# A change to a kernel

A Trainium2 kernel in raw Bass. Each change is traced through the code before it is run; then its result is given, and at the end why.

## The inputs

The reference program's inputs, by name, type and shape:

~~~text
x: float32 [4, 256, 128]
ctx_1024: float32 [4, 1601, 128]
L0_xattn_Wq: float32 [128, 128]
L0_xattn_bq: float32 [128]
L0_xattn_Wk: float32 [128, 128]
L0_xattn_bk: float32 [128]
L0_xattn_Wv: float32 [128, 128]
L0_xattn_bv: float32 [128]
L0_xattn_Wo: float32 [128, 128]
L0_xattn_bo: float32 [128]
L0_ffn_Wr: float32 [8, 128]
L0_ffn_W1: float32 [8, 128, 512]
L0_ffn_b1: float32 [8, 512]
L0_ffn_Wo: float32 [512, 128]
L0_ffn_bo: float32 [128]
L0_ffn_gamma: float32 [128]
L0_ffn_beta: float32 [128]
~~~

## The kernel

This version passes the check below. Parts that the changes do not touch are left out, as marked.

~~~python
from contextlib import ExitStack
import numpy as np
import concourse.bass as bass
from concourse import mybir
F32 = mybir.dt.float32
BF16 = mybir.dt.bfloat16
I32 = mybir.dt.int32
ALU = mybir.AluOpType
ACT = mybir.ActivationFunctionType
AX = mybir.AxisListType
P = 128
B, L, D = 4, 256, 128
NK = 1601
H, DH = 16, 8
TOPK = NK // 2
NI, NE = 512, 8
KC = 13
KR = NK - (KC - 1) * P
QT = L // P
G = 2 * QT
NG = B * H * QT // G
NT = B * H * QT
RING = 4
CUT = 1024
PART = DH * 3
NSEG = 8
SEG = NK // NSEG
NV = 24
AIM = 10
SHIFT = 2.0
SLOPE = 1.0 / (2 * NK * 0.4)
STIFF = 150.0
BISECT = 48
BIG = 1e30
QSCALE = float(1.0 / np.sqrt(DH))
def build(nc, x, ctx, ctxT, WqT, bq, WkT, bk, WvT, bv, WoT, bo, WrT, W1, b1, Wf, bf, gamma, beta,
          ident_in, blocks_in, heads_in, ranks_in, firsts_in, out):
    with ExitStack() as es:
        def sb(name, shape, dt=F32):
            return es.enter_context(nc.sbuf_tensor(name, shape, dt))
        def sem(name):
            return es.enter_context(nc.semaphore(name))
        k_parts = nc.dram_tensor("k_parts", [B * H * PART, NK], BF16).ap()
        q_parts = [nc.dram_tensor(f"q_parts{g}", [B * H * PART, L], BF16).ap() for g in range(3)]
        heads_T = nc.dram_tensor("heads_T", [B * H * DH, L], F32).ap()
        S = sb("S", [P, RING * G * NK])
        y = sb("y", [P, NK])
        E = [sb(f"E{i}", [P, NK]) for i in range(2)]
        signs = sb("signs", [P, G, NK], mybir.dt.int8)
        kst = sb("kst", [P, 4, NK], BF16)
        qst = sb("qst", [P, 4, L], BF16)
        PT = [sb(f"PT{i}", [P, KC, L]) for i in range(2)]
# ... lines 53 to 55 left out
        cand = sb("cand", [P, G, NSEG * 8])
        cand2 = sb("cand2", [P, G, NSEG * 8])
        top = sb("top", [P, G, NV])
        hit = sb("hit", [P, G, NV - 1])
        pick = sb("pick", [P, G, NV - 1])
        trial = sb("trial", [P, G])
# ... lines 62 to 68 left out
        mx = sb("mx", [P, G, 2])
        shift = sb("shift", [P, NT])
        unit = sb("unit", [P, NT])
        nthr = sb("nthr", [P, NT])
        thr = sb("thr", [P, NT])
        nmax = sb("nmax", [P, NT])
        sgn = sb("sgn", [P, NT])
        fprev = sb("fprev", [P, NT])
        step_c = sb("step_c", [P, NT])
        ratio = sb("ratio", [P, NT])
        Z = sb("Z", [P, NT])
        c_aim = sb("c_aim", [P, G])
        c_one = sb("c_one", [P, G])
        c_stiff = sb("c_stiff", [P, G])
        c_neg = sb("c_neg", [P, G])
        g_wait, a_wait = sb("g_wait", [P, G]), sb("a_wait", [P, 1])
        g_f = sb("g_f", [P, G])
        g_df = sb("g_df", [P, G])
        g_num = sb("g_num", [P, G])
        g_old = sb("g_old", [P, G])
        g_den = sb("g_den", [P, G])
        g_r = sb("g_r", [P, G])
        g_e = sb("g_e", [P, G])
        lo, hi, mid, cnt, keep, w0, w1, w2 = (sb(n, [P, 1]) for n in ("lo", "hi", "mid", "cnt", "keep", "w0", "w1", "w2"))
        ident = sb("ident", [P, P])
        heads1 = sb("heads1", [P, H])
        ranks = sb("ranks", [P, NV - 1])
        firsts = sb("firsts", [P, NE])
        ones = sb("ones", [P, 1])
        wo = sb("wo", [P, D])
        wr = sb("wr", [P, NE])
# ... lines 100 to 102 left out
        ps = es.enter_context(nc.psum_tensor("ps", [P, 8, 512], F32))
        psf = ps[:].rearrange("p a b -> p (a b)")
        used = [0]
        def carve(n, dt=F32):
            a = S[:, used[0]:used[0] + n]
            used[0] += n
            if dt == BF16:
                a = a.bitcast(BF16)
            return a
# ... lines 112 to 169 left out
        s_stk = sem("s_stk")
        s_sc = sem("s_sc")
        s_ev = sem("s_ev")
        s_nm = sem("s_nm")
        s_cnt = [sem(f"s_cnt{i}") for i in range(4)]
        s_thr = [sem(f"s_thr{i}") for i in range(4)]
# ... lines 176 to 194 left out
        NCONST = 17
        NPE, NDV, NAC = 9, 10, 4
        EPE, EDV, EAC = 14, 19, 8
        def S_at(slot, k, a=0, n=NK):
            return S[:, bass.ds((slot * G + k) * NK + a, n)]
        def col(t, n=1):
            return bass.ds(t, n)
        def steps(eng, run):
            for s in range(4):
                run(s, [s >= i for i in range(5)])
            with eng.Fori(4, NG) as s:
                run(s, [True] * 5)
            for s in range(NG, NG + 4):
                run(s, [s - i < NG for i in range(5)])
        block = es.enter_context(nc.Block())
        @block.sync
        def _(sp):
            consts = [(ident, ident_in), (blocks, blocks_in), (heads1, heads_in), (ranks, ranks_in), (firsts, firsts_in),
                      (wq, WqT), (wk, WkT), (wv, WvT), (wo, WoT), (wr, WrT),
                      (bqc, bq.rearrange("(p a) -> p a", a=1)), (bkc, bk.rearrange("(p a) -> p a", a=1))]
            for dst, src in consts:
                sp.dma_start(dst[:, :], src).then_inc(s_const, 16)
            for dst, src in ((bvb, bv), (bob, bo), (bfb, bf), (gab, gamma), (beb, beta)):
                sp.dma_start(dst[:, :], src.rearrange("(a d) -> a d", a=1).broadcast_to([P, D])).then_inc(s_const, 16)
            sp.wait_ge(s_cset, 1)
            full = (KC - 1) * P
            with sp.Fori(0, B) as b:
                sp.wait_ge(s_pdve, b * NDV)
                sp.dma_start(cT, ctxT[bass.ds(b * D, D), :]).then_inc(s_pin, 16)
                sp.dma_start(cx[:, 0:KC - 1, 0:D],
                             ctx[bass.ds(b * NK, full), :].rearrange("(c p) d -> p c d", p=P)).then_inc(s_pin, 16)
                sp.dma_start(cx[0:KR, KC - 1, 0:D], ctx[bass.ds(b * NK + full, KR), :]).then_inc(s_pin, 16)
                sp.dma_start(xin, x[bass.ds(b * L, L), :].rearrange("(t p) d -> p t d", p=P)).then_inc(s_pin, 16)
                sp.wait_ge(s_pdve, b * NDV + 5)
                for g in range(3):
                    dst = q_parts[g][bass.ds(b * H * PART, H * PART), :].rearrange("(r j) q -> r j q", j=3)
                    for j in range(3):
                        sp.dma_start(dst[:, j, :], qp[g]).then_inc(s_pout, 16)
                sp.wait_ge(s_pdve, b * NDV + 10)
                dst = k_parts[bass.ds(b * H * PART, H * PART), :].rearrange("(r j) k -> r j k", j=3)
                for j in range(3):
                    sp.dma_start(dst[:, j, :], kp[j]).then_inc(s_pout, 16)
            sp.wait_ge(s_pout, B * 12 * 16)
            def run(s, on):
                if on[0]:
                    if not isinstance(s, int) or s >= 1:
                        sp.wait_ge(s_stk, 96 * s)
                    if not isinstance(s, int) or s >= 2:
                        sp.wait_ge(s_sc, 2 * G * (s - 1))
                    slot = s % 2 * 2
                    for g in range(3):
                        sp.dma_start(kst[32 * g:32 * g + PART, bass.ds(slot, 2), :],
                                     k_parts[bass.ds(s * 2 * PART, 2 * PART), :]
                                     .rearrange("(a r) k -> r a k", a=2)).then_inc(s_stk, 16)
                        sp.dma_start(qst[32 * g:32 * g + PART, bass.ds(slot, 2), :],
                                     q_parts[g][bass.ds(s * 2 * PART, 2 * PART), :]
                                     .rearrange("(a r) k -> r a k", a=2)).then_inc(s_stk, 16)
                if on[4]:
                    sp.wait_ge(s_ao, 2 * (s - 4) + 2)
                    sp.dma_start(heads_T[bass.ds((s - 4) * 2 * DH + DH, DH), :], osb[1][:]).then_inc(s_aw[1], 16)
                if on[3]:
                    sp.wait_ge(s_ao, 2 * (s - 3) + 1)
                    sp.dma_start(heads_T[bass.ds((s - 3) * 2 * DH, DH), :], osb[0][:]).then_inc(s_aw[0], 16)
            steps(sp, run)
            sp.wait_ge(s_p, NT)
            sp.wait_ge(s_exp, NT)
            sp.dma_start(w1s, W1.rearrange("e d n -> d e n")).then_inc(s_ew, 16)
            sp.dma_start(wfs, Wf.rearrange("(c p) d -> p c d", p=P)).then_inc(s_ew, 16)
            sp.dma_start(b1s[0:NE, :], b1).then_inc(s_ew, 16)
            sp.wait_ge(s_aw[0], 16 * NG)
            sp.wait_ge(s_aw[1], 16 * NG)
            with sp.Fori(0, B * QT) as n:
                sp.wait_ge(s_edve, n * EDV)
                sp.dma_start(ecT, heads_T[bass.ds(n // QT * D, D), bass.ds(n % QT * P, P)]).then_inc(s_ein, 16)
                sp.dma_start(ex, x[bass.ds(n * P, P), :]).then_inc(s_ein, 16)
                sp.wait_ge(s_edve, n * EDV + EDV)
                sp.dma_start(out[bass.ds(n * P, P), :], eout).then_inc(s_out, 16)
            sp.wait_ge(s_out, 16 * B * QT)
        @block.gpsimd
        def _(pool):
# ... lines 275 to 279 left out
            pool.memset(cx[:, :, D:D + 1], 1.0)
            pool.memset(c_aim[:], float(NK - 2 * (TOPK - AIM)))
            pool.memset(c_one[:], 1.0)
            pool.memset(c_stiff[:], STIFF)
            pool.memset(c_neg[:], -1.0)
            pool.memset(ratio[:], 1.0)
            pool.drain().then_inc(s_cset, 1)
            def correct(g, r):
                c = col(g * G, G)
                pool.wait_ge(s_cnt[r], G * (g + 1))
                pool.tensor_tensor(g_wait[:], c_one[:], c_one[:], ALU.mult)
                pool.tensor_tensor(g_f[:], sgn[:, c], c_aim[:], ALU.add)
                if r > 0:
                    pool.drain()
                    pool.tensor_tensor(g_df[:], fprev[:, c], g_f[:], ALU.subtract)
                    pool.tensor_tensor(g_old[:], ratio[:, c], c_stiff[:], ALU.mult)
                    pool.drain()
                    pool.tensor_tensor(g_num[:], step_c[:, c], g_df[:], ALU.mult)
                    pool.tensor_tensor(g_den[:], g_df[:], g_df[:], ALU.mult)
                    pool.drain()
                    pool.tensor_tensor(g_num[:], g_num[:], g_old[:], ALU.add)
                    pool.tensor_tensor(g_den[:], g_den[:], c_stiff[:], ALU.add)
                    pool.drain()
                    pool.tensor_tensor(g_den[:], g_den[:], c_neg[:], ALU.pow)
                    pool.drain()
                    pool.tensor_tensor(g_r[:], g_num[:], g_den[:], ALU.mult)
                    pool.drain()
                    pool.tensor_scalar(g_r[:], g_r[:], 0.4, 2.2, ALU.max, ALU.min)
                    pool.drain()
                    pool.tensor_tensor(ratio[:, c], g_r[:], c_one[:], ALU.mult)
                pool.drain()
                pool.tensor_tensor(step_c[:, c], g_f[:], ratio[:, c], ALU.mult)
                pool.tensor_tensor(fprev[:, c], g_f[:], c_one[:], ALU.mult)
                pool.drain()
                pool.tensor_tensor(g_e[:], step_c[:, c], unit[:, c], ALU.mult)
                pool.drain()
                pool.tensor_tensor(nthr[:, c], nthr[:, c], g_e[:], ALU.subtract).then_inc(s_thr[r + 1], 1)
            def lay_v(g, a):
                if not isinstance(g, int) or g >= 1:
                    pool.wait_ge(s_av, 2 * g - 1 + a)
                pool.tensor_copy(vst[a][:, 0:KC - 1, :],
                                 V_all[:, 0:KC - 1, bass.ds(g * 2 * DH + a * DH, DH)])
                pool.tensor_copy(vst[a][0:KR, KC - 1, :],
                                 V_all[0:KR, KC - 1, bass.ds(g * 2 * DH + a * DH, DH)]).then_inc(s_vst, 1)
            pool.wait_ge(s_pdve, B * NDV)
            def run(s, on):
                if on[3]:
                    lay_v(s - 3, 0)
                if on[1]:
                    correct(s - 1, 0)
                if on[3]:
                    lay_v(s - 3, 1)
                if on[1]:
                    correct(s - 1, 1)
                    correct(s - 1, 2)
            steps(pool, run)
        @block.scalar
        def _(act):
            with act.Fori(0, B) as b:
                act.wait_ge(s_pst, b + 1)
                act.activation(rstd, agg[:, :, 1], ACT.Sqrt, bias=eps5[:]).then_inc(s_pact, 1)
                act.wait_ge(s_pdve, b * NDV)
                act.wait_ge(s_ppe, b * NPE + 2)
                act.activation(kf, psf[:, 0:NK], ACT.Identity, bias=bkc[:]).then_inc(s_pact, 1)
                act.wait_ge(s_ppe, b * NPE + 4)
                act.activation(xnT, ps[:, 4, 0:L], ACT.Copy).then_inc(s_pact, 1)
                act.wait_ge(s_pdve, b * NDV + 8)
                act.activation(sig, var, ACT.Sqrt).then_inc(s_pact, 1)
            act.wait_ge(s_pdve, B * NDV)
            def count(g, r, k):
                t = g * G + k
                if r == 0:
                    if k == 0 and (not isinstance(g, int) or g >= 1):
                        act.wait_ge(s_cnt[3], G * g)
                    act.wait_ge(s_ev, 2 * G * g + 2 * k + 2)
                elif k == 0:
                    act.wait_ge(s_thr[r], g + 1)
                    act.activation(a_wait[:], ones[:], ACT.Copy)
                act.activation(signs[:, k, :], S_at(g % RING, k), ACT.Sign, bias=nthr[:, col(t)],
                               accum_out=sgn[:, col(t)]).then_inc(s_cnt[r], 1)
            def copy_a(g, k):
                act.wait_ge(s_ta, g * G + k + 1)
                if k % 2 == 0 and (not isinstance(g, int) or g >= 1):
                    act.wait_ge(s_av, 2 * g - 1 + k // 2)
                for i in range(2):
                    ins = act.activation(PT[k // 2][:, 4 * i:4 * i + 4, k % 2 * P:k % 2 * P + P],
                                         ps[:, 4 + i, :].rearrange("p (c q) -> p c q", c=4), ACT.Copy)
                ins.then_inc(s_ca, 1)
            def head_out(g, a):
                act.wait_ge(s_av, 2 * g + a + 1)
                if not isinstance(g, int) or g >= 1:
                    act.wait_ge(s_aw[a], 16 * g)
                act.activation(osb[a][:], ps[0:DH, 6, 0:L], ACT.Copy).then_inc(s_ao, 1)
            def run(s, on):
                for k in range(G):
                    if on[3]:
                        t = (s - 3) * G + k
                        if k == 0:
                            act.wait_ge(s_sel, s - 2)
                        if k >= 2 or not isinstance(s, int) or s > 3:
                            act.wait_ge(s_tb, t - 1)
                        act.activation(E[k % 2][:], S_at((s - 3) % RING, k), ACT.Exp,
                                       bias=nmax[:, col(t)]).then_inc(s_exp, 1)
                    if k > 0 and on[3]:
                        copy_a(s - 3, k - 1)
                    if k == 0 and on[4]:
                        copy_a(s - 4, G - 1)
                    if k == 2 and on[4]:
                        head_out(s - 4, 1)
                    if on[1]:
                        for kk in range(G):
                            count(s - 1, k, kk)
                    if k == 3 and on[3]:
                        head_out(s - 3, 0)
            steps(act, run)
            with act.Fori(0, B * QT) as n:
                act.wait_ge(s_epe, n * EPE + 2)
                act.activation(ecnT, ps[:, 1, 0:P], ACT.Copy).then_inc(s_eact, 1)
                act.wait_ge(s_edve, n * EDV + 4)
                act.activation(ers, eag[:, 1:2], ACT.Sqrt, bias=eps5[:]).then_inc(s_eact, 1)
                act.wait_ge(s_epe, n * EPE + 4)
                act.activation(exnT, ps[:, 3, 0:P], ACT.Copy).then_inc(s_eact, 1)
                act.wait_ge(s_epe, n * EPE + 6)
                act.activation(eoneT[0:NE, :], ps[0:NE, 1, 0:P], ACT.Copy).then_inc(s_eact, 1)
                act.wait_ge(s_epe, n * EPE + 7)
                act.activation(eacc, ps[:, 2, :], ACT.Copy).then_inc(s_eact, 1)
                act.wait_ge(s_edve, n * EDV + 16)
                act.activation(egel, eacc, ACT.Gelu).then_inc(s_eact, 1)
                act.wait_ge(s_epe, n * EPE + 12)
                act.activation(egT, ps[:, 1, :], ACT.Copy).then_inc(s_eact, 1)
                act.wait_ge(s_edve, n * EDV + 18)
                act.activation(ers, eag[:, 1:2], ACT.Sqrt, bias=eps12[:]).then_inc(s_eact, 1)
        @block.tensor
        def _(pe):
            pe.wait_ge(s_const, 16 * NCONST)
            pe.wait_ge(s_cset, 1)
            with pe.Fori(0, B) as b:
# ... lines 417 to 420 left out
                for c in range(KC):
                    m = P if c < KC - 1 else KR
                    mm = pe.matmul(vps[0:m, c, :], cT[:, c * P:c * P + m], wv, start=True, stop=True)
                mm.then_inc(s_ppe, 1)
                for c in range(4):
                    n = min(512, NK - 512 * c)
                    mm = pe.matmul(ps[:, c, 0:n], wk, cT[:, 512 * c:512 * c + n], start=True, stop=True)
                mm.then_inc(s_ppe, 1)
                pe.wait_ge(s_pdve, b * NDV + 2)
                for c in range(KC):
                    m = P if c < KC - 1 else KR
                    mm = pe.matmul(ps[:, 6, 0:D + 1], cx[0:m, c, 0:D], cx[0:m, c, :],
                                   start=(c == 0), stop=(c == KC - 1))
                mm.then_inc(s_ppe, 1)
                for t in range(QT):
                    mm = pe.transpose(ps[:, 4, t * P:t * P + P], xn[:, t, :], ident[:])
                mm.then_inc(s_ppe, 1)
                pe.wait_ge(s_pdve, b * NDV + 3)
                pe.matmul(ps[:, 7, 0:D], gram[:, 0:D], wk, start=True, stop=True)
                pe.matmul(ps[0:1, 7, D:2 * D], gram[:, D:D + 1], wk, start=True, stop=True)
                pe.matmul(ps[:, 7, 2 * D:2 * D + 1], wk, gram[:, D:D + 1],
                          start=True, stop=True).then_inc(s_ppe, 1)
                pe.wait_ge(s_pact, b * NAC + 3)
                pe.matmul(ps[:, 5, 0:L], wq, xnT, start=True, stop=True).then_inc(s_ppe, 1)
                pe.wait_ge(s_pdve, b * NDV + 4)
                pe.matmul(ps[:, 6, 0:D], wk, t1, start=True, stop=False)
                pe.matmul(ps[:, 6, 0:D], krow[0:1, :], nkrow[0:1, :],
                          start=False, stop=True).then_inc(s_ppe, 1)
                pe.wait_ge(s_pdve, b * NDV + 6)
                pe.matmul(ps[:, 4, 0:L], cov, qf, start=True, stop=True).then_inc(s_ppe, 1)
                pe.wait_ge(s_pdve, b * NDV + 7)
                for t in range(QT):
                    pe.matmul(ps[:, 7, t * 32:t * 32 + H], zq[:, t * P:t * P + P], heads1[:], start=True, stop=True)
                    mm = pe.matmul(ps[:, 7, t * 32 + H:t * 32 + 2 * H], qf[:, t * P:t * P + P], mb,
                                   start=True, stop=True)
                mm.then_inc(s_ppe, 1)
            pe.wait_ge(s_pdve, B * NDV)
            def transposes_a(g, k):
                t = g * G + k
                pe.wait_ge(s_p, t + 1)
                if not isinstance(g, int) or g * G + k >= 1:
                    pe.wait_ge(s_cb, t)
                for c in range(8):
                    mm = pe.transpose(ps[:, 4 + c // 4, c % 4 * P:c % 4 * P + P],
                                      E[k % 2][:, c * P:c * P + P], ident[:])
                mm.then_inc(s_ta, 1)
            def transposes_b(g, k):
                t = g * G + k
                pe.wait_ge(s_ca, t + 1)
                for c in range(8, KC):
                    m = P if c < KC - 1 else KR
                    mm = pe.transpose(ps[0:m, 4 + (c - 8) // 4, c % 4 * P:c % 4 * P + P],
                                      E[k % 2][:, c * P:c * P + m], ident[:])
                mm.then_inc(s_tb, 1)
            def head(g, a):
                pe.wait_ge(s_cb, g * G + 2 * a + 2)
                pe.wait_ge(s_ca, g * G + 2 * a + 2)
                pe.wait_ge(s_vst, 2 * g + a + 1)
                if not isinstance(g, int) or 2 * g + a >= 1:
                    pe.wait_ge(s_ao, 2 * g + a)
                for c in range(KC):
                    m = P if c < KC - 1 else KR
                    mm = pe.matmul(ps[0:DH, 6, 0:L], vst[a][0:m, c, :], PT[a][0:m, c, :],
                                   start=(c == 0), stop=(c == KC - 1))
                mm.then_inc(s_av, 1)
            def run(s, on):
                for k in range(G):
                    if on[0]:
                        if k == 0:
                            pe.wait_ge(s_stk, 96 * (s + 1))
                        slot = s % 2 * 2 + k // 2
                        for piece in range(2):
                            if not isinstance(s, int) or s * G + k >= 1:
                                pe.wait_ge(s_ev, 2 * G * s + 2 * k - 1 + piece)
                            a, e = (0, CUT) if piece == 0 else (CUT, NK)
                            while a < e:
                                n = min(512, e - a)
                                mm = pe.matmul(psf[:, a:a + n], qst[:, bass.ds(slot, 1), k % 2 * P:k % 2 * P + P]
                                               .rearrange("p a q -> p (a q)"),
                                               kst[:, bass.ds(slot, 1), a:a + n].rearrange("p a k -> p (a k)"),
                                               start=True, stop=True)
                                a += n
                            mm.then_inc(s_sc, 1)
                    if k == 0 and on[4]:
                        transposes_b(s - 4, G - 1)
                    if k > 0 and on[3]:
                        transposes_b(s - 3, k - 1)
                    if k == 1 and on[4]:
                        head(s - 4, 1)
                    if k == 3 and on[3]:
                        head(s - 3, 0)
                    if k == 3 and on[2]:
                        pe.wait_ge(s_badr, s - 1)
                        pe.matmul(ps[0:1, 7, 0:G], ones[:], bad[:], start=True, stop=True).then_inc(s_badc, 1)
                    if on[3]:
                        transposes_a(s - 3, k)
            steps(pe, run)
            pe.wait_ge(s_ew, 48)
            with pe.Fori(0, B * QT) as n:
# ... lines 520 to 526 left out
                pe.wait_ge(s_eact, a + 1)
                pe.matmul(ps[:, 2, 0:D], ecnT, wo[:], start=True, stop=True).then_inc(s_epe, 1)
                pe.wait_ge(s_edve, v + 5)
                pe.transpose(ps[:, 3, 0:P], exn, ident[:]).then_inc(s_epe, 1)
                pe.wait_ge(s_eact, a + 3)
                pe.matmul(ps[:, 0, 0:NE], exnT, wr[:], start=True, stop=True).then_inc(s_epe, 1)
                pe.wait_ge(s_edve, v + 8)
                pe.transpose(ps[0:NE, 1, 0:P], eone, ident[:]).then_inc(s_epe, 1)
                pe.wait_ge(s_eact, a + 4)
                pe.matmul(ps[:, 2, :], eoneT[0:NE, :], b1s[0:NE, :], start=True,
                          stop=True).then_inc(s_epe, 1)
                for e in range(NE):
                    if e >= 4:
                        pe.wait_ge(s_edve, v + 8 + e - 3)
                    mm = pe.matmul(ps[:, 4 + e % 4, :], exnT, w1s[:, e, :], start=True, stop=True)
                    if e % 2:
                        mm.then_inc(s_epe, 1)
                pe.wait_ge(s_eact, a + 6)
                for c in range(NI // P):
                    mm = pe.transpose(ps[:, 1, c * P:c * P + P], egel[:, c * P:c * P + P], ident[:])
                mm.then_inc(s_epe, 1)
                pe.wait_ge(s_eact, a + 7)
                for c in range(NI // P):
                    mm = pe.matmul(ps[:, 3, 0:D], egT[:, c * P:c * P + P], wfs[:, c, :],
                                   start=(c == 0), stop=(c == NI // P - 1))
                mm.then_inc(s_epe, 2)
        @block.vector
        def _(dve):
            dve.wait_ge(s_const, 16 * NCONST)
            dve.wait_ge(s_cset, 1)
            def parts(src, res, out3):
                dve.tensor_copy(out3[0], src)
                dve.drain()
                dve.tensor_tensor(res, src, out3[0], ALU.subtract)
                dve.drain()
                dve.tensor_copy(out3[1], res)
                dve.drain()
                dve.tensor_tensor(res, res, out3[1], ALU.subtract)
                dve.drain()
                return dve.tensor_copy(out3[2], res)
            with dve.Fori(0, B) as b:
# ... lines 568 to 588 left out
                dve.wait_ge(s_ppe, o + 3)
                dve.tensor_scalar(gram, ps[:, 6, 0:D + 1], 1.0 / NK, None, ALU.mult).then_inc(s_pdve, 1)
                dve.wait_ge(s_ppe, o + 5)
                dve.tensor_copy(t1, ps[:, 7, 0:D])
# ... lines 593 to 595 left out
                dve.drain()
                dve.tensor_scalar(mb, heads1[:], kb, None, ALU.mult).then_inc(s_pdve, 1)
                dve.wait_ge(s_ppe, o + 6)
                dve.wait_ge(s_pout, b * 192)
# ... lines 600 to 607 left out
                st = ps[:, 7, 0:QT * 32].rearrange("p (t s) -> p t s", t=QT)
                dve.tensor_scalar(var, st[:, :, 0:H], 0.0, None, ALU.max).then_inc(s_pdve, 1)
                dve.wait_ge(s_pact, b * NAC + 4)
                c = bass.ds(b * H * QT, H * QT)
                by_t = lambda arr: arr[:, c].rearrange("p (h t) -> p t h", t=QT)
                dve.tensor_scalar(by_t(unit), sig, SLOPE, None, ALU.mult)
                dve.tensor_scalar(by_t(nthr), sig, -SHIFT, None, ALU.mult)
                dve.scalar_tensor_tensor(by_t(shift), sig, SHIFT, st[:, :, H:2 * H],
                                         ALU.mult, ALU.subtract).then_inc(s_pdve, 1)
                parts(kf, kres, kp).then_inc(s_pdve, 1)
            def select(g, k):
                t = g * G + k
                dve.wait_ge(s_cnt[3], t + 1)
                if k == 0:
                    dve.tensor_scalar(trial[:], nthr[:, col(g * G, G)], -1.0, None, ALU.mult)
                    dve.drain()
                sc = S_at(g % RING, k)
                dve.scalar_tensor_tensor(y[:], sc, trial[:, k:k + 1], sc, ALU.is_le, ALU.mult)
                dve.drain()
                for i in range(NSEG):
                    e = (i + 1) * SEG if i < NSEG - 1 else NK
                    dve.max(cand[:, k, 8 * i:8 * i + 8], y[:, i * SEG:e])
                dve.drain()
                dve.max(top[:, k, 0:8], cand[:, k, :])
                dve.drain()
                dve.match_replace(cand2[:, k, :], top[:, k, 0:8], cand[:, k, :], 0.0)
                dve.drain()
                dve.max(top[:, k, 8:16], cand2[:, k, :])
                dve.drain()
                dve.match_replace(cand2[:, k, :], top[:, k, 8:16], cand2[:, k, :], 0.0)
                dve.drain()
                dve.max(top[:, k, 16:24], cand2[:, k, :])
            def settle(g):
                c = col(g * G, G)
                n = NV - 1
                dve.tensor_scalar(rank[:], sgn[:, c], -0.5, TOPK - NK / 2 + 0.25, ALU.mult, ALU.add)
                dve.tensor_reduce(seg8[:], cand[:, :, 7:8 * NSEG:8], AX.X, ALU.max)
                dve.drain()
                dve.tensor_scalar(rank[:], rank[:], 2.0 ** 23, -2.0 ** 23, ALU.add, ALU.add)
                dve.drain()
                dve.tensor_tensor(hit[:], ranks[:].unsqueeze(1).broadcast_to([P, G, n]),
                                  rank[:].unsqueeze(2).broadcast_to([P, G, n]), ALU.is_equal)
                dve.drain()
                dve.tensor_tensor(pick[:], hit[:], top[:, :, 0:n], ALU.mult)
                dve.drain()
                dve.tensor_reduce(thr[:, c], pick[:], AX.X, ALU.add)
                dve.drain()
                dve.tensor_tensor(pick[:], hit[:], top[:, :, 1:n + 1], ALU.mult)
                dve.drain()
                dve.tensor_reduce(nxt[:], pick[:], AX.X, ALU.add)
                dve.drain()
                dve.tensor_tensor(nxt[:], nxt[:], seg8[:], ALU.max)
                dve.tensor_tensor(bad2[:], top[:, :, 1], trial[:], ALU.is_lt)
                dve.drain()
                dve.tensor_tensor(bad[:], nxt[:], thr[:, c], ALU.is_lt)
                dve.tensor_scalar(seg8[:], thr[:, c], 0.0, None, ALU.is_gt)
                dve.drain()
                dve.tensor_tensor(bad[:], bad[:], bad2[:], ALU.mult)
                dve.drain()
                dve.tensor_tensor(bad[:], bad[:], seg8[:], ALU.mult)
                dve.drain()
                dve.tensor_scalar(bad[:], bad[:], -1.0, 1.0, ALU.mult, ALU.add).then_inc(s_badr, 1)
# ... lines 670 to 719 left out
            def copy_b(g, k):
                dve.wait_ge(s_tb, g * G + k + 1)
                q = slice(k % 2 * P, k % 2 * P + P)
                dve.tensor_copy(PT[k // 2][:, 8:12, q], ps[:, 4, :].rearrange("p (c q) -> p c q", c=4))
                dve.tensor_copy(PT[k // 2][0:KR, 12, q], ps[0:KR, 5, 0:P]).then_inc(s_cb, 1)
            def run(s, on):
                for k in range(G):
                    if on[2]:
                        select(s - 2, k)
                    if k == 3 and on[2]:
                        dve.drain()
                        settle(s - 2)
                    if on[3]:
                        g = s - 3
                        dve.wait_ge(s_exp, g * G + k + 1)
                        e = E[k % 2][:]
                        dve.scalar_tensor_tensor(e, S_at(g % RING, k), thr[:, col(g * G + k)], e,
                                                 ALU.is_ge, ALU.mult,
                                                 accum_out=Z[:, col(g * G + k)]).then_inc(s_p, 1)
                    if on[0]:
                        t = s * G + k
                        for piece in range(2):
                            a, n = (0, CUT) if piece == 0 else (CUT, NK - CUT)
                            dve.wait_ge(s_sc, 2 * t + piece + 1)
                            dve.tensor_scalar(S_at(s % RING, k, a, n), psf[:, a:a + n], shift[:, col(t)], None,
                                              ALU.add, ALU.max, accum_out=mx[:, k, piece:piece + 1]
                                              ).then_inc(s_ev, 1)
                    if k == 0 and on[4]:
                        copy_b(s - 4, G - 1)
                    if k > 0 and on[3]:
                        copy_b(s - 3, k - 1)
                if on[0]:
                    dve.drain()
                    dve.tensor_tensor(nmax[:, col(s * G, G)], mx[:, :, 0], mx[:, :, 1], ALU.max)
                    dve.drain()
                    dve.tensor_scalar(nmax[:, col(s * G, G)], nmax[:, col(s * G, G)], -1.0, None, ALU.mult)
                if on[2]:
                    g = s - 2
                    dve.wait_ge(s_badc, g + 1)
                    dve.tensor_copy(badi[:, 0:G], ps[0:1, 7, 0:G])
                    dve.tensor_reduce(badf[:], ps[0:1, 7, 0:G], AX.X, ALU.add)
                    dve.drain()
                    dve.tensor_copy(badi[:, G:G + 1], badf[:])
                    dve.drain()
                    rows = dve.value_load(badi[0:1, G:G + 1], min_val=0, max_val=G * P)
                    with dve.If(rows > 0):
                        with dve.Fori(0, G) as k:
                            mine = dve.value_load(badi[0:1, bass.ds(k, 1)], min_val=0, max_val=P)
                            with dve.If(mine > 0):
                                bisect(g, k)
                    dve.drain().then_inc(s_sel, 1)
            steps(dve, run)
            dve.wait_ge(s_ew, 48)
            with dve.Fori(0, B * QT) as n:
                o, a = n * EPE, n * EAC
                def done(ins, n=1):
                    ins.then_inc(s_edve, n)
                def layernorm_stats(src):
                    dve.bn_stats(est, src)
                    dve.drain()
                    done(dve.bn_aggr(eag, est))
# ... lines 781 to 833 left out
def kernel(**inputs):
# ... lines 835 to 839 left out
    arrays = {
# ... lines 841 to 853 left out
        "ranks": np.tile(np.arange(1, NV, dtype=np.float32), (P, 1)),
        "firsts": np.tile(np.arange(NE, 0, -1, dtype=np.float32), (P, 1)),
    }
    args = []
    for name in arrays:
        arrays[name] = np.ascontiguousarray(arrays[name])
        args.append(nc.dram_tensor(f"in_{name}", arrays[name].shape, F32, kind="ExternalInput").ap())
    args.append(nc.dram_tensor("out", (B * L, D), F32, kind="ExternalOutput").ap())
# ... lines 862 to 865 left out
~~~

## The check

Each version is built for the chip and then run in the instruction-level simulator with its race detector on. The run must end, and the outputs must be finite and agree with the reference within bounds. A version can fail by a data race, a semaphore race, a deadlock, NaN or inf, wrong values, a read of memory that it has not written, or a refusal by the build. The simulator fills memory that was never written with NaN and refuses most reads of bytes that still belong to an earlier tile.

## Change 1, to the kernel above

~~~diff
--- before.py
+++ after.py
@@ -26,10 +26,12 @@
 NSEG = 8
 SEG = NK // NSEG
 NV = 24
-AIM = 10
+AIM = 8
+LAST_AIM = 9
+LEAN = 0.2
 SHIFT = 2.0
 SLOPE = 1.0 / (2 * NK * 0.4)
-STIFF = 150.0
+STIFF = 600.0
 BISECT = 48
 BIG = 1e30
 QSCALE = float(1.0 / np.sqrt(DH))
@@ -77,18 +79,19 @@
         step_c = sb("step_c", [P, NT])
         ratio = sb("ratio", [P, NT])
         Z = sb("Z", [P, NT])
-        c_aim = sb("c_aim", [P, G])
-        c_one = sb("c_one", [P, G])
-        c_stiff = sb("c_stiff", [P, G])
-        c_neg = sb("c_neg", [P, G])
-        g_wait, a_wait = sb("g_wait", [P, G]), sb("a_wait", [P, 1])
-        g_f = sb("g_f", [P, G])
-        g_df = sb("g_df", [P, G])
-        g_num = sb("g_num", [P, G])
-        g_old = sb("g_old", [P, G])
-        g_den = sb("g_den", [P, G])
-        g_r = sb("g_r", [P, G])
-        g_e = sb("g_e", [P, G])
+        c_aim = sb("c_aim", [P, G // 2])
+        c_one = sb("c_one", [P, G // 2])
+        c_stiff = sb("c_stiff", [P, G // 2])
+        c_neg = sb("c_neg", [P, G // 2])
+        g_wait, a_wait = sb("g_wait", [P, G // 2]), sb("a_wait", [P, 2])
+        g_f = sb("g_f", [P, G // 2])
+        g_df = sb("g_df", [P, G // 2])
+        g_num = sb("g_num", [P, G // 2])
+        g_old = sb("g_old", [P, G // 2])
+        g_den = sb("g_den", [P, G // 2])
+        g_r = sb("g_r", [P, G // 2])
+        g_e = sb("g_e", [P, G // 2])
+        g_d = sb("g_d", [P, G // 2])
         lo, hi, mid, cnt, keep, w0, w1, w2 = (sb(n, [P, 1]) for n in ("lo", "hi", "mid", "cnt", "keep", "w0", "w1", "w2"))
         ident = sb("ident", [P, P])
         heads1 = sb("heads1", [P, H])
@@ -200,12 +203,14 @@
         def col(t, n=1):
             return bass.ds(t, n)
         def steps(eng, run):
+            def stages(s):
+                return [0 <= s - i < NG for i in range(5)] + [s + 1 < NG]
             for s in range(4):
-                run(s, [s >= i for i in range(5)])
-            with eng.Fori(4, NG) as s:
-                run(s, [True] * 5)
-            for s in range(NG, NG + 4):
-                run(s, [s - i < NG for i in range(5)])
+                run(s, stages(s))
+            with eng.Fori(4, NG - 1) as s:
+                run(s, [True] * 6)
+            for s in range(NG - 1, NG + 4):
+                run(s, stages(s))
         block = es.enter_context(nc.Block())
         @block.sync
         def _(sp):
@@ -284,13 +289,13 @@
             pool.memset(c_neg[:], -1.0)
             pool.memset(ratio[:], 1.0)
             pool.drain().then_inc(s_cset, 1)
-            def correct(g, r):
-                c = col(g * G, G)
-                pool.wait_ge(s_cnt[r], G * (g + 1))
+            def correct(g, r, h):
+                c = col(g * G + h * G // 2, G // 2)
+                pool.wait_ge(s_cnt[r], G * g + (h + 1) * G // 2)
                 pool.tensor_tensor(g_wait[:], c_one[:], c_one[:], ALU.mult)
                 pool.tensor_tensor(g_f[:], sgn[:, c], c_aim[:], ALU.add)
+                pool.drain()
                 if r > 0:
-                    pool.drain()
                     pool.tensor_tensor(g_df[:], fprev[:, c], g_f[:], ALU.subtract)
                     pool.tensor_tensor(g_old[:], ratio[:, c], c_stiff[:], ALU.mult)
                     pool.drain()
@@ -306,12 +311,23 @@
                     pool.drain()
                     pool.tensor_scalar(g_r[:], g_r[:], 0.4, 2.2, ALU.max, ALU.min)
                     pool.drain()
-                    pool.tensor_tensor(ratio[:, c], g_r[:], c_one[:], ALU.mult)
-                pool.drain()
-                pool.tensor_tensor(step_c[:, c], g_f[:], ratio[:, c], ALU.mult)
-                pool.tensor_tensor(fprev[:, c], g_f[:], c_one[:], ALU.mult)
-                pool.drain()
-                pool.tensor_tensor(g_e[:], step_c[:, c], unit[:, c], ALU.mult)
+                    pool.tensor_tensor(g_d[:], g_f[:], g_r[:], ALU.mult)
+                else:
+                    pool.tensor_tensor(g_d[:], g_f[:], c_one[:], ALU.mult)
+                if r < 2:
+                    pool.tensor_tensor(fprev[:, c], g_f[:], c_one[:], ALU.mult)
+                    if r > 0:
+                        pool.tensor_tensor(ratio[:, c], g_r[:], c_one[:], ALU.mult)
+                    pool.drain()
+                    pool.tensor_tensor(step_c[:, c], g_d[:], c_one[:], ALU.mult)
+                else:
+                    pool.drain()
+                    pool.tensor_scalar(g_num[:], g_d[:], 0.0, 2 * LEAN, ALU.max, ALU.mult)
+                    pool.tensor_scalar(g_den[:], g_d[:], 1 - LEAN, 2.0 * (LAST_AIM - AIM), ALU.mult, ALU.add)
+                    pool.drain()
+                    pool.tensor_tensor(g_d[:], g_num[:], g_den[:], ALU.add)
+                    pool.drain()
+                pool.tensor_tensor(g_e[:], g_d[:], unit[:, c], ALU.mult)
                 pool.drain()
                 pool.tensor_tensor(nthr[:, c], nthr[:, c], g_e[:], ALU.subtract).then_inc(s_thr[r + 1], 1)
             def lay_v(g, a):
@@ -326,12 +342,14 @@
                 if on[3]:
                     lay_v(s - 3, 0)
                 if on[1]:
-                    correct(s - 1, 0)
+                    correct(s - 1, 0, 0)
+                    correct(s - 1, 0, 1)
                 if on[3]:
                     lay_v(s - 3, 1)
                 if on[1]:
-                    correct(s - 1, 1)
-                    correct(s - 1, 2)
+                    for r in range(1, 3):
+                        correct(s - 1, r, 0)
+                        correct(s - 1, r, 1)
             steps(pool, run)
         @block.scalar
         def _(act):
@@ -352,9 +370,9 @@
                     if k == 0 and (not isinstance(g, int) or g >= 1):
                         act.wait_ge(s_cnt[3], G * g)
                     act.wait_ge(s_ev, 2 * G * g + 2 * k + 2)
-                elif k == 0:
-                    act.wait_ge(s_thr[r], g + 1)
-                    act.activation(a_wait[:], ones[:], ACT.Copy)
+                elif k % 2 == 0:
+                    act.wait_ge(s_thr[r], 2 * g + k // 2 + 1)
+                    act.activation(a_wait[:, k // 2:k // 2 + 1], ones[:], ACT.Copy)
                 act.activation(signs[:, k, :], S_at(g % RING, k), ACT.Sign, bias=nthr[:, col(t)],
                                accum_out=sgn[:, col(t)]).then_inc(s_cnt[r], 1)
             def copy_a(g, k):
@@ -372,6 +390,9 @@
                 act.activation(osb[a][:], ps[0:DH, 6, 0:L], ACT.Copy).then_inc(s_ao, 1)
             def run(s, on):
                 for k in range(G):
+                    if on[1]:
+                        count(s - 1, k, 0)
+                        count(s - 1, k, 1)
                     if on[3]:
                         t = (s - 3) * G + k
                         if k == 0:
@@ -387,8 +408,8 @@
                     if k == 2 and on[4]:
                         head_out(s - 4, 1)
                     if on[1]:
-                        for kk in range(G):
-                            count(s - 1, k, kk)
+                        count(s - 1, k, 2)
+                        count(s - 1, k, 3)
                     if k == 3 and on[3]:
                         head_out(s - 3, 0)
             steps(act, run)
@@ -483,24 +504,29 @@
                     mm = pe.matmul(ps[0:DH, 6, 0:L], vst[a][0:m, c, :], PT[a][0:m, c, :],
                                    start=(c == 0), stop=(c == KC - 1))
                 mm.then_inc(s_av, 1)
+            def scores(s, k):
+                if k == 0:
+                    pe.wait_ge(s_stk, 96 * (s + 1))
+                slot = s % 2 * 2 + k // 2
+                for piece in range(2):
+                    if not isinstance(s, int) or s * G + k >= 1:
+                        pe.wait_ge(s_ev, 2 * G * s + 2 * k - 1 + piece)
+                    a, e = (0, CUT) if piece == 0 else (CUT, NK)
+                    while a < e:
+                        n = min(512, e - a)
+                        mm = pe.matmul(psf[:, a:a + n], qst[:, bass.ds(slot, 1), k % 2 * P:k % 2 * P + P]
+                                       .rearrange("p a q -> p (a q)"),
+                                       kst[:, bass.ds(slot, 1), a:a + n].rearrange("p a k -> p (a k)"),
+                                       start=True, stop=True)
+                        a += n
+                    mm.then_inc(s_sc, 1)
+            scores(0, 0)
             def run(s, on):
                 for k in range(G):
-                    if on[0]:
-                        if k == 0:
-                            pe.wait_ge(s_stk, 96 * (s + 1))
-                        slot = s % 2 * 2 + k // 2
-                        for piece in range(2):
-                            if not isinstance(s, int) or s * G + k >= 1:
-                                pe.wait_ge(s_ev, 2 * G * s + 2 * k - 1 + piece)
-                            a, e = (0, CUT) if piece == 0 else (CUT, NK)
-                            while a < e:
-                                n = min(512, e - a)
-                                mm = pe.matmul(psf[:, a:a + n], qst[:, bass.ds(slot, 1), k % 2 * P:k % 2 * P + P]
-                                               .rearrange("p a q -> p (a q)"),
-                                               kst[:, bass.ds(slot, 1), a:a + n].rearrange("p a k -> p (a k)"),
-                                               start=True, stop=True)
-                                a += n
-                            mm.then_inc(s_sc, 1)
+                    if on[0] and k < G - 1:
+                        scores(s, k + 1)
+                    if on[5] and k == G - 1:
+                        scores(s + 1, 0)
                     if k == 0 and on[4]:
                         transposes_b(s - 4, G - 1)
                     if k > 0 and on[3]:
@@ -628,18 +654,18 @@
                     e = (i + 1) * SEG if i < NSEG - 1 else NK
                     dve.max(cand[:, k, 8 * i:8 * i + 8], y[:, i * SEG:e])
                 dve.drain()
-                dve.max(top[:, k, 0:8], cand[:, k, :])
-                dve.drain()
-                dve.match_replace(cand2[:, k, :], top[:, k, 0:8], cand[:, k, :], 0.0)
-                dve.drain()
-                dve.max(top[:, k, 8:16], cand2[:, k, :])
-                dve.drain()
-                dve.match_replace(cand2[:, k, :], top[:, k, 8:16], cand2[:, k, :], 0.0)
-                dve.drain()
-                dve.max(top[:, k, 16:24], cand2[:, k, :])
             def settle(g):
                 c = col(g * G, G)
                 n = NV - 1
+                for i in range(3):
+                    src = cand if i == 0 else cand2
+                    for k in range(G):
+                        dve.max(top[:, k, 8 * i:8 * i + 8], src[:, k, :])
+                    dve.drain()
+                    if i < 2:
+                        for k in range(G):
+                            dve.match_replace(cand2[:, k, :], top[:, k, 8 * i:8 * i + 8], src[:, k, :], 0.0)
+                        dve.drain()
                 dve.tensor_scalar(rank[:], sgn[:, c], -0.5, TOPK - NK / 2 + 0.25, ALU.mult, ALU.add)
                 dve.tensor_reduce(seg8[:], cand[:, :, 7:8 * NSEG:8], AX.X, ALU.max)
                 dve.drain()
@@ -724,10 +750,17 @@
                 dve.tensor_copy(PT[k // 2][0:KR, 12, q], ps[0:KR, 5, 0:P]).then_inc(s_cb, 1)
             def run(s, on):
                 for k in range(G):
+                    if on[0]:
+                        t = s * G + k
+                        for piece in range(2):
+                            a, n = (0, CUT) if piece == 0 else (CUT, NK - CUT)
+                            dve.wait_ge(s_sc, 2 * t + piece + 1)
+                            dve.tensor_scalar(S_at(s % RING, k, a, n), psf[:, a:a + n], shift[:, col(t)], None,
+                                              ALU.add, ALU.max, accum_out=mx[:, k, piece:piece + 1]
+                                              ).then_inc(s_ev, 1)
                     if on[2]:
                         select(s - 2, k)
                     if k == 3 and on[2]:
-                        dve.drain()
                         settle(s - 2)
                     if on[3]:
                         g = s - 3
@@ -736,14 +769,6 @@
                         dve.scalar_tensor_tensor(e, S_at(g % RING, k), thr[:, col(g * G + k)], e,
                                                  ALU.is_ge, ALU.mult,
                                                  accum_out=Z[:, col(g * G + k)]).then_inc(s_p, 1)
-                    if on[0]:
-                        t = s * G + k
-                        for piece in range(2):
-                            a, n = (0, CUT) if piece == 0 else (CUT, NK - CUT)
-                            dve.wait_ge(s_sc, 2 * t + piece + 1)
-                            dve.tensor_scalar(S_at(s % RING, k, a, n), psf[:, a:a + n], shift[:, col(t)], None,
-                                              ALU.add, ALU.max, accum_out=mx[:, k, piece:piece + 1]
-                                              ).then_inc(s_ev, 1)
                     if k == 0 and on[4]:
                         copy_b(s - 4, G - 1)
                     if k > 0 and on[3]:
~~~

### Trace

1. The diff, in order.
   - Constants: AIM 8, new LAST_AIM and LEAN, STIFF 600.
   - Pool scratch tiles shrink to [P, 2]; `a_wait` becomes [P, 2]; new `g_d`.
   - `steps`: a sixth flag `s + 1 < NG`; the Fori covers 4..NG-2; the tail starts at NG-1.
   - `correct` gains a half h, touching s_cnt, s_thr, nthr, ratio, step_c and fprev.
   - Pool `run` calls both halves.
   - `count` waits on s_thr at k = 0 and k = 2; counts 0 and 1 move ahead of Exp.
   - PE: `scores` is pulled out and runs one tile ahead (banks 0-3, s_stk, s_ev, s_sc).
   - DVE: the top-24 extraction moves into `settle`; the eviction moves ahead of `select`.

2. Loop numbers. B*H*QT = 128 tiles, G = 4, so NG = 32. `stages(3)` is [T,T,T,T,F,T]. The Fori runs 4..30 with all flags true; at 30, s+1 = 31 < 32 holds. At 31 the flags are on[0..4] true and on[5] false. Each group is scored once: tile (0,0) before the loop, (s,1..3) at k = 0..2, and (s+1,0) at k = 3. The other engines see the same five flags as before. The counts agree.

3. `correct` slices. `g * G + h * G // 2` gives 4g and 4g+2. Its waits on s_cnt[r] are 4g+2 and 4g+4, met by counts k = 0,1 and then all four. s_thr[r+1] rises by two per group. `act.wait_ge(s_thr[r], 2 * g + k // 2 + 1)` asks for 2g+1 at k = 0 and 2g+2 at k = 2. These match.

4. Pool reads after writes. g_f is drained before either branch. g_r is drained before `g_d`. For r < 2 a drain stands between `g_d` and its readers step_c and g_e. For r = 2, g_num and g_den are drained, then g_d is drained, before g_e. ratio was memset to 1.0 and is first read at r = 1; fprev and step_c are written at r = 0. Every new name is written before it is read, and all operands are SBUF [128, 2]. This closes.

5. Readers of nthr. At k == 0 `select` runs `dve.tensor_scalar(trial[:], nthr[:, col(g * G, G)], ...)` after `dve.wait_ge(s_cnt[3], t + 1)`. It reads four columns. Does s_cnt[3] = 4g+1 cover columns 2 and 3? That increment comes from count(g,3,0), which waited only for s_thr[3] >= 2g+1, the first half. `correct(g, 2, 1)` writes columns 4g+2 and 4g+3 and signals 2g+2, which Act waits for only before count(g,3,2).

6. Is there an indirect order? For a middle g, head_out(g-2,0) follows count(g,3,3) on Act. SP waits for it through s_ao before loading stacks g+2, and DVE evicts (g+2,0) before select(g,0), so the chain s_stk, s_sc would order it. For g = 0 that chain is absent: at s = 1 on[3] is false, so neither Exp nor head_out exists. Up to the `trial` read, DVE at s = 2 has waits only on s_sc and s_cnt[3] >= 1. Pool's other signal, s_vst, starts at s = 3. The write of nthr columns 2,3 and the trial read are therefore unordered at g = 0. The same holds at g = 30 and 31, where no eviction precedes select. This is a data race in the code. Whether the two are close in time depends on about twenty small Pool steps against one 1601-element Sign.

7. PE run-ahead against SP. At k = 3 PE now runs:
   `if on[5] and k == G - 1: scores(s + 1, 0)`
   and only afterwards `if k == 3 and on[3]: head(s - 3, 0)`. Inside `scores`, k == 0 means `pe.wait_ge(s_stk, 96 * (s + 1))` with s replaced by s+1. What must SP have done by then?
   - s = 0: PE wants s_stk >= 192. SP at s = 0 has no s_ao wait; at s = 1 it waits s_stk >= 96 and loads. This is met.
   - s = 1: PE wants 288. SP at s = 2 waits s_stk >= 192 and s_sc >= 8. Tiles (0,0)..(0,3) give 8. This is met.
   - s = 2: PE wants 384. SP at s = 3 waits s_sc >= 16; group 1 is fully scored by PE's s = 1, k = 2. This is met.
   - s = 3: PE wants 96*5 = 480. The six transfers of SP's s = 4 are needed, since s = 0..3 give 384.

8. SP before s = 4. In SP's run(3), on[3] is true, so after the loads of group 3 it executes `sp.wait_ge(s_ao, 2 * (s - 3) + 1)`, that is s_ao >= 1. The first s_ao increment is Act's head_out(0,0), which waits `s_av, 2 * g + a + 1` = 1. The first s_av increment is the last matmul of head(0,0) on PE. That call sits at s = 3, k = 3, behind scores(4,0). The Trainium skill's tensor engine page says matmuls start in program order; only weight loads are pulled ahead. Nothing lets head(0,0) pass the blocked wait.

9. The cycle is PE scores(4,0) -> s_stk 480 -> SP run(4) -> s_ao 1 -> Act head_out(0,0) -> s_av 1 -> PE head(0,0), behind scores(4,0). Could another increment fill one of these? s_stk is raised only by SP's stack loads, s_av only in `head`, and s_ao only in `head_out`. In the old order scores(4,0) came at s = 4, k = 0, after head(0,0), so no cycle existed. This stop is certain on every schedule.

10. The rest, briefly.
    - Moving the eviction before `select` at s writes ring slot s % 4, while select reads (s-2) % 4 and Exp reads (s-3) % 4, so the slots differ.
    - Slot s % 4 last held group s-4, whose DVE read was earlier, with a `dve.drain()` between, and whose Act reads precede its s_exp.
    - `settle` is called with cand drained at the end of `select`; its rounds drain between max and match_replace, so values are kept.
    - `bad` and bank 7 are unaffected.
    - bisect is left out in print; it decides nothing here.

11. Weighing. Two faults stand. The trial read at g = 0 lacks an order and comes earlier in program time, but whether it is reported depends on how the detector treats that pair. The PE/SP/Act cycle at s = 3 stops the run on every schedule. The forecast is a hang, with a reported data race on nthr as the main alternative.

Verdict before the run: it deadlocks (chance of passing: 2 in 100).

### Result

The version failed with a data race.

~~~text
RaceCondition: Single-core race (core 0)
WRITE(nthr) without proper synchronization with prior op READ(nthr) which is DVE instruction #151, but this WRITE is only synchronized with DVE instructions through #136.
Prior Instruction I-3139 : DVE TensorScalarPtr wait:S[s_cnt3]>=1 out=[dt.float32@trial_set:[[4, 128], [1, 4]]] in=[dt.float32@nthr_set:[[128, 128], [1, 4]], -1] op0=AluOpType.mult reverse0=False op1=AluOpType.bypass reverse1=False apply_transpose=False is_tensor_scalar_addr=False is_scalar_tensor_tensor=False is_tensor_tensor_scan=False negate_second_output=False 
Current Instruction I-507 :  PL TensorTensor out=[dt.float32@nthr_set+2:[[128, 128], [1, 2]]] in=[dt.float32@nthr_set+2:[[128, 128], [1, 2]], dt.float32@g_e_set:[[2, 128], [1, 2]]] op=AluOpType.subtract  update:S[s_thr3]++1
Prior Instruction Traceback:
  File
~~~

## Trying a fix

Steps 5 and 6 found it: DVE's `trial` read of four `nthr` columns waits `s_cnt3>=1`, while Pool's write at `nthr_set+2`, raising `s_thr3`, is the second half. Read each half after its own count. Steps 7 to 9's cycle remains; `scores(s + 1, 0)` must follow `head(s - 3, 0)`.

~~~diff
--- before.py
+++ after.py
@@ -526,6 +526,4 @@
                     if on[0] and k < G - 1:
                         scores(s, k + 1)
-                    if on[5] and k == G - 1:
-                        scores(s + 1, 0)
                     if k == 0 and on[4]:
                         transposes_b(s - 4, G - 1)
@@ -536,4 +534,6 @@
                     if k == 3 and on[3]:
                         head(s - 3, 0)
+                    if on[5] and k == G - 1:
+                        scores(s + 1, 0)
                     if k == 3 and on[2]:
                         pe.wait_ge(s_badr, s - 1)
@@ -645,6 +645,6 @@
                 t = g * G + k
                 dve.wait_ge(s_cnt[3], t + 1)
-                if k == 0:
-                    dve.tensor_scalar(trial[:], nthr[:, col(g * G, G)], -1.0, None, ALU.mult)
+                if k % 2 == 0:
+                    dve.tensor_scalar(trial[:, k:k + 2], nthr[:, col(g * G + k, 2)], -1.0, None, ALU.mult)
                     dve.drain()
                 sc = S_at(g % RING, k)
~~~

At k = 0 and 2, `select` waits for 4g+1 and 4g+3, which follow `s_thr[3]` at 2g+1 and 2g+2, so each half of `nthr` is final. With `head(s - 3, 0)` issued first, Act can raise `s_ao` and SP can load group s+1; nothing on that path needs the later transposes or `s_badc`. Counts and storage stay unchanged. The remaining risks are a race later in the run, left-out `bisect`, and the new aiming constants. Chance of passing: 84 in 100.

The patched version passed the check.

The run confirms the pair of mends in the simulator, not either alone; the patched version was not run on a chip. The patch cures the race by reading each half behind its own count; a wait for `s_cnt[3]` >= 4g+3 at k = 0 would also do. The cycle never ran. PE gives up part of the run-ahead: `scores(s + 1, 0)` now follows `transposes_b(s - 3, 2)` and `head(s - 3, 0)`.

## Why change 1 failed

A wait covers only the writes that are ordered before the increments it counts; the code and the message show it. Before the change one `correct` wrote all four columns ahead of its single increment, so the first count of round 3 covered them. The Trainium skill's page "Trainium Architecture — The Big Picture" says engines synchronize only through semaphores, so a chip is exposed too: an early read would leave half of `trial` stale while `sgn` counts against the new threshold (not run).

The trace in hindsight. Steps 5 and 6 found the race, but step 11 ranked it second, because the cycle "stops the run on every schedule". It also hedged on "how the detector treats that pair", though step 6 had found no order between the two accesses. Step 11 even says that the read "comes earlier in program time", but the forecast does not use it, and the two faults were not placed in the engines' orders. The read is at DVE's s = 2, and the write comes before the end of that stage, since `select(0, 2)` waits for `s_cnt[3]` >= 3, which follows `s_thr[3]` >= 2. PE reaches `scores(4, 0)` only after `scores(3, 3)`, which needs `s_ev` >= 29, thus evictions from DVE's s = 3. So the race comes before the hang.

Step 6 is also wrong in part. It leaves out g = 1: at SP's s = 2 `on[3]` is false, so no `s_ao` wait comes before the loads of the stacks of group 3. For middle groups its chain runs from `head_out(g-2, 0)` to `scores(g+2, 0)`, yet in the failing version PE issues `scores(g+2, 0)` before `head(g-2, 0)`. That chain is the cycle of step 9 and cannot complete there, so it protects nothing. The cycle itself holds against the printed code, though no run reached it.

To carry over. When a change splits one signalled update into parts, check for every reader that still takes more than one part that its waits cover all the parts it reads. With two faults found, place both in each engine's order before ranking them, since a race in an early group can be reported before a certain hang in a later one.
